# A change to a kernel

A Trainium2 kernel in raw Bass. Each change is traced through the code before it is run; then its result is given, and at the end why.

## The inputs

From the reference program:

~~~python
kernel_name = 'mk_adj_preln_d2_adj_r2_76f7c5'
~~~

The reference program's inputs, by name, type and shape:

~~~text
x: float32 [1354, 256]
adj: int32 [1354, 1354]
L0_gnn_a: float32 [512, 1]
L1_gnn_in_W: float32 [256, 256]
L1_gnn_in_b: float32 [256]
L1_gnn_out_W: float32 [256, 256]
L1_gnn_out_b: float32 [256]
L1_gnn_r_W: float32 [256, 768]
L1_gnn_r_b: float32 [256]
L1_gnn_z_W: float32 [256, 768]
L1_gnn_z_b: float32 [256]
L1_gnn_h_W: float32 [256, 768]
L1_gnn_h_b: float32 [256]
L1_gnn_o1_W: float32 [256, 256]
L1_gnn_o1_b: float32 [256]
L1_gnn_o2_W: float32 [256, 256]
L1_gnn_o2_b: float32 [256]
~~~

## The kernel

This version passes the check below.

~~~python
from contextlib import ExitStack
import concourse.bass as bass
from concourse import mybir
ALU = mybir.AluOpType
ACT = mybir.ActivationFunctionType
F32 = mybir.dt.float32
F32R = mybir.dt.float32r
I32 = mybir.dt.int32
P = 128
BANK = 512
STEPS = 5
EPS = 1e-5
NEG_BIG = 9000000000000000.0
SLOTS = 11264
Z, R, H = 0, 1, 2
def gat_ggnn_kernel(nc, x, adj, a, in_W, in_b, out_W, out_b, r_W, r_b, z_W, z_b, h_W, h_b,
                    o1_W, o1_b, o2_W, o2_b, out):
    N, DIM = x.shape
    assert DIM == 2 * P and N % 2 == 0
    NT = -(-N // P)
    LAST = N - (NT - 1) * P
    rows = [P] * (NT - 1) + [LAST]
    FT = NT - 1
    G3 = 3 * DIM
    TPC = BANK // P
    starts = list(range(0, N, BANK))
    chunks = [(c0, min(BANK, N - c0)) for c0 in starts]
    NC = len(chunks)
    LC = NC - 1
    assert NC == 3
    chunk_tiles = [[t for t in range(NT) if t * P // BANK == c] for c in range(NC)]
    early_tiles = [t for t in range(NT) if t * P // BANK < LC]
    late_tiles = chunk_tiles[LC]
    x1_dram = nc.dram_tensor("x1_scratch", (N, DIM), F32).ap()
    oT_dram = nc.dram_tensor("oT_scratch", (P, 4 * DIM), F32).ap()
    ctx = ExitStack()
    with ctx:
        base = -(-nc.sbuf_base // 32) * 32
        def place(name, shape, dtype, offset):
            words = 1
            for n in shape[1:]:
                words *= n
            offset += offset % 8
            assert base + offset + 4 * words <= nc.sbuf_usable_end, (name, offset)
            return nc.alloc_sbuf_tensor_at(name, shape, dtype, offset=base + offset, align_bytes=8), \
                offset + 4 * words
        A_rows, at = place("A_rows", [P, NT, N], F32R, 0)
        cols_at = at
        A_cols, at = place("A_cols", [P, NT, N], F32R, at)
        ident_r, at = place("ident_r", [P, P], F32R, at)
        degree_col, at = place("degree_col", [P, NT], F32, at)
        ones, at = place("ones", [P, P], F32R, at)
        beta, at = place("beta", [P, 2, 6], F32, at)
        gate_b, at = place("gate_b", [P, 6], F32, at)
        arena = at
        W_hi, at = place("W_hi", [P, 6, G3], F32R, arena)
        W_lo, at = place("W_lo", [P, 6, G3], F32R, at)
        nodes_at = at
        S_hi, lo_at = place("S_hi", [P, NT, DIM], F32R, nodes_at)
        S_lo, at = place("S_lo", [P, NT, DIM], F32R, lo_at)
        ST, at = place("ST", [P, 2, N], F32, at)
        uv_at = at
        UV_hi, at = place("UV_hi", [P, 4, BANK], F32R, at)
        UV_lo, at = place("UV_lo", [P, 4, BANK], F32R, at)
        SC_hi, at = place("SC_hi", [P, 2, BANK], F32R, at)
        SC_lo, at = place("SC_lo", [P, 2, BANK], F32R, at)
        tmp, at = place("tmp", [P, BANK], F32, at)
        degree_at = at
        DEG, at = place("DEG", [P, 2, N], F32, at)
        scores, at = place("scores", [P, 2, N], F32, arena)
        leaky_even, at = place("leaky_even", [P, N], F32, at)
        b_row, at = place("b_row", [P, N], F32, at)
        row_copy, _ = place("row_copy", [P, N], F32, at)
        centred, at = place("centred", [P, NT, DIM], F32, at)
        assert at <= nodes_at
        PT, at = place("PT", [P, 2, NT, P], F32, nodes_at)
        h, at = place("h", [P, NT, DIM], F32, lo_at)
        product, at = place("product", [P, NT, DIM], F32, nodes_at)
        W_f32, at = place("W_f32", [P, 6, G3], F32, uv_at)
        X, at = place("X", [P, NT, DIM], F32, at)
        assert at <= degree_at + 4 * N
        leaky_odd, at = place("leaky_odd", [P, N], F32, degree_at + 4 * N)
        leaky = [leaky_even, leaky_odd]
        at = uv_at - 4 * chunks[LC][1]
        stats, at = place("stats", [P, NT, 6], F32, at)
        mean_var, at = place("mean_var", [P, NT, 2], F32, at)
        std, at = place("std", [P, NT], F32, at)
        neg_mean, at = place("neg_mean", [P, NT], F32, at)
        rstd, at = place("rstd", [P, NT], F32, at)
        newton, at = place("newton", [P, NT], F32, at)
        a_col, at = place("a_col", [P, NT], F32, at)
        b_col, at = place("b_col", [P, NT], F32, at)
        row_max, at = place("row_max", [P, NT], F32, at)
        neg_max, at = place("neg_max", [P, NT], F32, at)
        row_sum, at = place("row_sum", [P, NT], F32, at)
        warm, at = place("warm", [P, 2], F32, at)
        inv_sum, at = place("inv_sum", [P, NT], F32, at)
        assert at <= uv_at
        gate_nat, at = place("gate_nat", [P, 3, 2, G3], F32, cols_at)
        gate_T, at = place("gate_T", [P, 4, G3], F32, at)
        msg_nat, at = place("msg_nat", [P, 2, 2, DIM], F32, at)
        msg_bias, at = place("msg_bias", [P, 2, DIM], F32, at)
        bias_product, at = place("bias_product", [P, 12, DIM], F32, at)
        a_bc, at = place("a_bc", [P, 2, DIM], F32, at)
        o_nat, at = place("o_nat", [P, 2, 2, DIM], F32, at)
        oT_out, at = place("oT_out", [P, 2, 2, DIM], F32, at)
        assert at <= 2 * cols_at
        o_T, at = place("o_T", [P, 2, 2, DIM], F32, 0)
        o1_bias, at = place("o1_bias", [P, 2], F32, at)
        o2_bias, at = place("o2_bias", [P, DIM], F32, at)
        x1_back, at = place("x1_back", [P, NT, DIM], F32, at)
        result, at = place("result", [P, NT, DIM], F32, at)
        assert at <= cols_at
        YT, at = place("YT", [P, 2, N], F32, cols_at)
        def f32(ap):
            return ap.bitcast(F32)
        ident = f32(ident_r[:, :])
        uvp = ctx.enter_context(nc.psum_tensor("uvp", [P, 4, BANK], F32))
        gp = ctx.enter_context(nc.psum_tensor("gp", [P, 4, BANK], F32))
        def sem(name):
            return ctx.enter_context(nc.semaphore(name))
        a_in, msg_in, bias_in, gate_b_in = sem("a_in"), sem("msg_in"), sem("bias_in"), sem("gate_b_in")
        x_in = [sem(f"x_in{q}") for q in range(NC)]
        gate_in = [sem(f"gate_in{g}") for g in range(3)]
        adj_in = [sem(f"adj_in{t}") for t in range(NT)]
        o_nat_in, oT_stored = sem("o_nat_in"), sem("oT_stored")
        x1_out, o_in, x1_in, result_out = sem("x1_out"), sem("o_in"), sem("x1_in"), sem("result_out")
        ident_ready = sem("ident_ready")
        var_ready, std_ready = sem("var_ready"), sem("std_ready")
        mean_ready, centred_ready = sem("mean_ready"), sem("centred_ready")
        b_ready, b_full, b_copied, a_ready = sem("b_ready"), sem("b_full"), sem("b_copied"), sem("a_ready")
        wt_full, wt_copied = sem("wt_full"), sem("wt_copied")
        fused_full, fused_copied = sem("fused_full"), sem("fused_copied")
        beta_ready, h_ready, late_h_ready = sem("beta_ready"), sem("h_ready"), sem("late_h_ready")
        row_summed, row_summed_odd = sem("row_summed"), sem("row_summed_odd")
        at_full, at_copied = sem("at_full"), sem("at_copied")
        leaky_ready, score_ready, prob_ready = sem("leaky_ready"), sem("score_ready"), sem("prob_ready")
        pt_full, pt_copied = sem("pt_full"), sem("pt_copied")
        att_full, x1_ready = sem("att_full"), sem("x1_ready")
        w_hi_ready, w_ready = sem("w_hi_ready"), sem("w_ready")
        ln2_ready, ln2_T_full, st_ready = (sem(n) for n in
                                                        ("ln2_ready", "ln2_T_full", "st_ready"))
        degree_full, degree_ready = sem("degree_full"), sem("degree_ready")
        uv_full, uv_hi, uv_ready = sem("uv_full"), sem("uv_hi"), sem("uv_ready")
        sc_ready = sem("sc_ready")
        r_full, r_sum, r_act, r_used, rs_ready = (sem(n) for n in
                                                  ("r_full", "r_sum", "r_act", "r_used", "rs_ready"))
        z_full, z_sum, z_act = sem("z_full"), sem("z_sum"), sem("z_act")
        h_full, h_sum, h_act = sem("h_full"), sem("h_sum"), sem("h_act")
        updated = sem("updated")
        t_full, t_hi, t_ready = sem("t_full"), sem("t_hi"), sem("t_ready")
        oT_full, oT_copied, y_full, y_ready = sem("oT_full"), sem("oT_copied"), sem("y_full"), sem("y_ready")
        r_out_full, x1b_ready, result_ready = sem("r_out_full"), sem("x1b_ready"), sem("result_ready")
        dve_done, loop_done = sem("dve_done"), sem("loop_done")
        pool_done = sem("pool_done")
        b_banks = [uvp[:, 2, :], uvp[:, 3, :], gp[:, 1, :]]
        y_banks = [uvp[:, 2, :], uvp[:, 3, :], uvp[:, 0, :], uvp[:, 1, :], gp[:, 0, :], gp[:, 1, :]]
        out_banks = [gp[:, 2, :], gp[:, 3, :], uvp[:, 2, :], uvp[:, 3, :]]
        ln2_banks = [gp[:, 0, :], gp[:, 1, :], gp[:, 2, :], uvp[:, 3, :], gp[:, 3, :], uvp[:, 0, :]]
        fills = [list(range(q, min(q + TPC, NT))) for q in range(0, NT, TPC)]
        NF = len(fills)
        H_SPLIT = 3
        block = ctx.enter_context(nc.Block())
        @block.sync
        def _(sp):
            gates = ((Z, z_W, z_b), (R, r_W, r_b), (H, h_W, h_b))
            for q in range(NC):
                t0, t1 = chunk_tiles[q][0], min(chunk_tiles[q][-1] + 1, FT)
                sp.dma_start(X[:, t0:t1, :],
                             x[t0 * P:t1 * P, :].rearrange("(t p) d -> p t d", p=P)).then_inc(x_in[q], 16)
                if q == 0:
                    sp.dma_start(a_bc[:, :, :].rearrange("p k d -> p (k d)"),
                                 a.rearrange("k o -> o k").to_broadcast([P, 2 * DIM])).then_inc(a_in, 16)
                if q == LC:
                    sp.dma_start(X[0:LAST, FT, :], x[FT * P:N, :]).then_inc(x_in[LC], 16)
                    for k, w in enumerate((in_W, out_W)):
                        sp.dma_start(msg_nat[:, k, :, :], w.rearrange("(c p) k -> p c k", p=P)).then_inc(msg_in, 16)
                g, w, _ = gates[q]
                sp.dma_start(gate_nat[:, g, :, :], w.rearrange("(c p) k -> p c k", p=P)).then_inc(gate_in[g], 16)
            for k, b in enumerate((in_b, out_b)):
                sp.dma_start(msg_bias[:, k, :], b.rearrange("(o m) -> o m", o=1).to_broadcast([P, DIM])).then_inc(bias_in, 16)
            with nc.allow_non_contiguous_dma(reason="256 biases, one to a partition"):
                for g, _, b in gates:
                    sp.dma_start(gate_b[:, 2 * g:2 * g + 2], b.rearrange("(c p) -> p c", p=P)).then_inc(gate_b_in, 16)
            for k, w in enumerate((o1_W, o2_W)):
                sp.dma_start(o_nat[:, k, :, :], w.rearrange("(c p) k -> p c k", p=P)).then_inc(o_nat_in, 16)
            sp.wait_ge(oT_copied, 2)
            sp.dma_start(oT_dram, oT_out[:, :, :, :].rearrange("p k c m -> p (k c m)")).then_inc(oT_stored, 16)
            for t in range(NT):
                sp.wait_ge(x1_ready, t + 1)
                sp.dma_start(x1_dram[t * P:t * P + rows[t], :], X[0:rows[t], t, :]).then_inc(x1_out, 16)
            sp.wait_ge(uv_full, 4 * NC * STEPS)
            sp.wait_ge(oT_stored, 16)
            sp.dma_start(o_T[:, :, :, :].rearrange("p k c m -> p (k c m)"), oT_dram).then_inc(o_in, 16)
            with nc.allow_non_contiguous_dma(reason="256 biases, one to a partition"):
                sp.dma_start(o1_bias[:, :], o1_b.rearrange("(c p) -> p c", p=P)).then_inc(o_in, 16)
            sp.dma_start(o2_bias[:, :], o2_b.rearrange("(o m) -> o m", o=1).to_broadcast([P, DIM])).then_inc(x1_in, 16)
            sp.dma_start(x1_back[:, 0:FT, :], x1_dram[0:FT * P, :].rearrange("(t p) d -> p t d", p=P)).then_inc(x1_in, 16)
            sp.dma_start(x1_back[0:LAST, FT, :], x1_dram[FT * P:N, :]).then_inc(x1_in, 16)
            n = 0
            for t in range(0, NT, 2):
                n += 1
                sp.wait_ge(result_ready, min(t + 2, NT))
                if t + 1 < FT:
                    sp.dma_start(out[t * P:(t + 2) * P, :].rearrange("(t p) d -> p t d", p=P),
                                 result[:, t:t + 2, :]).then_inc(result_out, 16)
                else:
                    sp.dma_start(out[t * P:t * P + rows[t], :], result[0:rows[t], t, :]).then_inc(result_out, 16)
                    if t + 1 < NT:
                        n += 1
                        sp.dma_start(out[FT * P:N, :], result[0:LAST, FT, :]).then_inc(result_out, 16)
            sp.wait_ge(result_out, 16 * n)
            sp.wait_ge(x1_out, 16 * NT)
        @block.gpsimd
        def _(pool):
            pool.memset(ident, 0.0).then_inc(pool_done, 1)
            pool.wait_ge(pool_done, 1)
            pool.affine_select(out=ident_r[:, :], in_=ident, compare_op=ALU.not_equal, fill=1.0,
                               base=0, pattern=[[-1, P]], channel_multiplier=1).then_inc(ident_ready, 1)
            pool.memset(f32(ones[:, :]), 1.0).then_inc(ident_ready, 1)
            pool.wait_ge(gate_in[H], 16)
            for t in range(NT):
                pool.dma_start(A_rows[0:rows[t], t, :], adj[t * P:t * P + rows[t], :]).then_inc(adj_in[t], 16)
        @block.scalar
        def _(act):
            act.wait_ge(ident_ready, 2)
            act.activation(warm[:, 0:1], f32(ones[:, 0:1]), ACT.Sqrt)
            def gate_blocks(g):
                for pair in range(3):
                    f = 3 * g + pair
                    act.wait_ge(wt_full, f + 1)
                    dst = gate_T if pair < 2 else W_f32
                    kk = 2 * pair if pair < 2 else 4
                    act.activation(dst[:, kk:kk + 2, g * DIM:(g + 1) * DIM],
                                   gp[:, f % 4, :].rearrange("p (k m) -> p k m", k=2), ACT.Copy).then_inc(wt_copied, 1)
            for c in range(NC):
                act.wait_ge(mean_ready, c + 1)
                for t in chunk_tiles[c]:
                    act.activation(centred[0:rows[t], t, :], X[0:rows[t], t, :], ACT.Relu,
                                   bias=neg_mean[0:rows[t], t:t + 1]).then_inc(centred_ready, 1)
                if c == LC:
                    act.wait_ge(var_ready, 1)
                    act.activation(std[:, :], mean_var[:, :, 1], ACT.Sqrt).then_inc(std_ready, 1)
                if c < LC:
                    gate_blocks(c)
            act.activation(warm[:, 1:2], f32(ones[:, 0:1]), ACT.Exp)
            def fused(f):
                act.wait_ge(fused_full, f + 1)
                if f < 4:
                    act.activation(W_f32[:, f, 0:BANK], uvp[:, f, :], ACT.Copy).then_inc(fused_copied, 1)
                else:
                    act.activation(W_f32[:, f - 4, BANK:G3], gp[:, f - 4, 0:G3 - BANK],
                                   ACT.Copy).then_inc(fused_copied, 1)
            def leaky_scores(t):
                if t == 1:
                    act.wait_ge(a_ready, 2)
                if t >= 2:
                    act.wait_ge(score_ready, t - 1)
                act.activation(leaky[t % 2][0:rows[t], :], b_row[0:rows[t], :], ACT.Identity,
                               bias=a_col[0:rows[t], t:t + 1]).then_inc(leaky_ready, 1)
            def scale_h(tiles):
                for t in tiles:
                    p = rows[t]
                    act.activation(h[0:p, t, :], centred[0:p, t, :], ACT.Identity,
                                   scale=rstd[0:p, t:t + 1]).then_inc(h_ready, 1)
            fused(0)
            fused(1)
            for q, tiles in enumerate(fills):
                n = min(N, (tiles[-1] + 1) * P) - tiles[0] * P
                act.wait_ge(b_full, q + 1)
                act.activation(b_row[:, tiles[0] * P:tiles[0] * P + n], b_banks[q][:, 0:n], ACT.Copy).then_inc(b_copied, 1)
            act.wait_ge(b_copied, NF)
            act.wait_ge(a_ready, 1)
            leaky_scores(0)
            gate_blocks(H)
            fused(2)
            scale_h(range(H_SPLIT))
            fused(3)
            for k in range(2):
                act.wait_ge(oT_full, k + 1)
                act.activation(oT_out[:, k, :, :], uvp[:, k, :].rearrange("p (c m) -> p c m", c=2),
                               ACT.Copy).then_inc(oT_copied, 1)
            leaky_scores(1)
            def columns(t):
                p = rows[t]
                for q, tiles in enumerate(fills):
                    act.wait_ge(at_full, NF * t + q + 1)
                    full = [k for k in tiles if k < FT]
                    last = act.activation(A_cols[:, full[0]:full[-1] + 1, t * P:t * P + p],
                                          gp[:, q, 0:len(full) * P].rearrange("p (k i) -> p k i", i=P)[:, :, 0:p],
                                          ACT.Copy)
                    if FT in tiles:
                        last = act.activation(A_cols[0:LAST, FT, t * P:t * P + p],
                                              gp[0:LAST, q, (FT - tiles[0]) * P:(FT - tiles[0]) * P + p],
                                              ACT.Copy)
                    last.then_inc(at_copied, 1)
            def probabilities(t):
                p = rows[t]
                act.wait_ge(score_ready, t + 1)
                act.activation(scores[0:p, t % 2, :], scores[0:p, t % 2, :], ACT.Exp,
                               bias=neg_max[0:p, t:t + 1],
                               accum_out=row_sum[0:p, t:t + 1]).then_inc(prob_ready, 1)
            def add_up_rows(t):
                p = rows[t]
                if t == 0:
                    act.wait_ge(h_ready, H_SPLIT)
                    act.wait_ge(late_h_ready, 1)
                else:
                    act.wait_ge(row_summed, t // 2)
                act.activation(row_copy[0:p, :], f32(A_rows[0:p, t, :]), ACT.Copy,
                               accum_out=degree_col[0:p, t:t + 1]).then_inc(row_summed, 1)
            assert NT % 2
            probabilities(0)
            for t in range(NT):
                p = rows[t]
                if t >= 2:
                    act.wait_ge(att_full, t - 1)
                for q, tiles in enumerate(fills):
                    act.wait_ge(pt_full, NF * t + q + 1)
                    full = [k for k in tiles if k < FT]
                    last = act.activation(PT[:, t % 2, full[0]:full[-1] + 1, 0:p],
                                          uvp[:, q, 0:len(full) * P].rearrange("p (k i) -> p k i", i=P)[:, :, 0:p],
                                          ACT.Copy)
                    if FT in tiles:
                        last = act.activation(PT[0:LAST, t % 2, FT, 0:p],
                                              uvp[0:LAST, q, (FT - tiles[0]) * P:(FT - tiles[0]) * P + p],
                                              ACT.Copy)
                    last.then_inc(pt_copied, 1)
                if t == 0:
                    for f in range(4, 8):
                        fused(f)
                else:
                    if t == 1:
                        act.wait_ge(beta_ready, 12)
                        act.wait_ge(oT_stored, 16)
                    columns(t - 1)
                if t + 2 < NT:
                    leaky_scores(t + 2)
                if t + 1 < NT:
                    probabilities(t + 1)
                if t % 2 and t >= 3:
                    add_up_rows(t - 3)
            add_up_rows(NT - 3)
            add_up_rows(NT - 1)
            act.wait_ge(row_summed, 1)
            act.activation(warm[:, 0:1], f32(ones[:, 0:1]), ACT.Sqrt)
            columns(NT - 1)
            act.wait_ge(var_ready, 2)
            act.activation(std[:, :], mean_var[:, :, 1], ACT.Sqrt).then_inc(std_ready, 1)
            act.wait_ge(pt_full, NF * NT)
            act.wait_ge(score_ready, NT)
            for g in range(3):
                act.activation(W_hi[:, :, g * DIM:(g + 1) * DIM], W_f32[:, :, g * DIM:(g + 1) * DIM],
                               ACT.Copy).then_inc(w_hi_ready, 1)
            for c, (c0, n) in enumerate(chunks):
                act.wait_ge(degree_full, c + 1)
                act.activation(DEG[:, 1, c0:c0 + n], uvp[:, c, 0:n], ACT.Copy).then_inc(degree_ready, 1)
            for f in range(2 * NC):
                c, m = divmod(f, 2)
                c0, n = chunks[c]
                bank = ln2_banks[f][:, 0:n]
                act.wait_ge(ln2_T_full, f + 1)
                act.activation(ST[:, m, c0:c0 + n], bank, ACT.Relu).then_inc(st_ready, 1)
            act.wait_ge(w_ready, 3)
            act.wait_ge(degree_full, 2 * NC)
            act.wait_ge(x1_out, 16 * NT)
            for c, (c0, n) in enumerate(chunks):
                act.activation(DEG[:, 0, c0:c0 + n], gp[:, c, 0:n], ACT.Copy).then_inc(degree_ready, 1)
            with act.Fori(0, STEPS) as step:
                def state_hi(k, bank, t0, count, p):
                    act.wait_ge(t_full, step * 6 + k + 1)
                    act.activation(S_hi[0:p, t0:t0 + count, :],
                                   bank[0:p, 0:count * DIM].rearrange("p (t d) -> p t d", d=DIM),
                                   ACT.Copy).then_inc(t_hi, 1)
                state_hi(0, gp[:, 2, :], late_tiles[0], len(late_tiles) - 1, P)
                state_hi(1, gp[:, 3, :], FT, 1, LAST)
                for c, (c0, n) in enumerate(chunks):
                    for b in range(4):
                        act.wait_ge(uv_full, step * 12 + 4 * c + b + 1)
                        act.activation(UV_hi[:, b, 0:n], uvp[:, b, 0:n], ACT.Copy).then_inc(uv_hi, 1)
                    for m in range(2):
                        act.wait_ge(r_sum, step * 6 + 2 * c + m + 1)
                        act.activation(gp[:, m, 0:n], gp[:, m, 0:n], ACT.Sigmoid,
                                       bias=gate_b[:, 2 * R + m:2 * R + m + 1]).then_inc(r_act, 1)
                    if c == LC:
                        for k in range(4):
                            state_hi(2 + k, uvp[:, k, :], 2 * k, 2, P)
                    for m in range(2):
                        act.wait_ge(z_sum, step * 6 + 2 * c + m + 1)
                        act.activation(gp[:, 2 + m, 0:n], gp[:, 2 + m, 0:n], ACT.Sigmoid,
                                       bias=gate_b[:, 2 * Z + m:2 * Z + m + 1]).then_inc(z_act, 1)
                    for m in range(2):
                        act.wait_ge(h_sum, step * 6 + 2 * c + m + 1)
                        act.activation(gp[:, m, 0:n], gp[:, m, 0:n], ACT.Tanh,
                                       bias=gate_b[:, 2 * H + m:2 * H + m + 1]).then_inc(h_act, 1)
            act.wait_ge(o_in, 32)
            for f in range(2 * NC):
                c, m = divmod(f, 2)
                c0, n = chunks[c]
                act.wait_ge(y_full, f + 1)
                act.activation(YT[:, m, c0:c0 + n], y_banks[f][:, 0:n], ACT.Tanh,
                               bias=o1_bias[:, m:m + 1]).then_inc(y_ready, 1)
        @block.vector
        def _(dve):
            chain = [0]
            def then(instruction):
                chain[0] += 1
                instruction.then_inc(dve_done, 1)
                dve.wait_ge(dve_done, chain[0])
            def statistics(tiles):
                for t in tiles:
                    last = dve.bn_stats(stats[0:rows[t], t, :], X[0:rows[t], t, :])
                then(last)
                for t in tiles:
                    last = dve.bn_aggr(mean_var[0:rows[t], t, :], stats[0:rows[t], t, :])
                return last
            def deviation():
                dve.tensor_scalar(mean_var[:, :, 1], mean_var[:, :, 1], EPS, None, ALU.add).then_inc(var_ready, 1)
            def reciprocal_deviation(turn):
                dve.wait_ge(std_ready, turn)
                then(dve.reciprocal(rstd[:, :], std[:, :]))
                then(dve.tensor_tensor(newton[:, :], rstd[:, :], rstd[:, :], ALU.mult))
                then(dve.tensor_tensor(newton[:, :], newton[:, :], mean_var[:, :, 1], ALU.mult))
                then(dve.tensor_scalar(newton[:, :], newton[:, :], -0.5, 1.5, ALU.mult, ALU.add))
                then(dve.tensor_tensor(rstd[:, :], rstd[:, :], newton[:, :], ALU.mult))
            def apply_a(half, col, t):
                p = rows[t]
                return dve.tensor_tensor_reduce(product[0:p, t, :], centred[0:p, t, :], a_bc[0:p, half, :], 1.0, 0.0,
                                                ALU.mult, ALU.add, col[0:p, t:t + 1])
            def normalise(t):
                p = rows[t]
                return dve.tensor_scalar(h[0:p, t, :], X[0:p, t, :], mean_var[0:p, t, 0:1], rstd[0:p, t:t + 1],
                                         ALU.subtract, ALU.mult)
            def penalty(t):
                p = rows[t]
                s = scores[0:p, t % 2, :]
                dve.wait_ge(adj_in[t], 16)
                if t >= 2:
                    dve.wait_ge(pt_full, NF * (t - 1))
                then(dve.tensor_scalar(s, f32(A_rows[0:p, t, :]), 0.0, NEG_BIG, ALU.is_le, ALU.mult))
            def score(t):
                p = rows[t]
                s = scores[0:p, t % 2, :]
                dve.wait_ge(leaky_ready, t + 1)
                then(dve.scalar_tensor_tensor(leaky[t % 2][0:p, :], leaky[t % 2][0:p, :], 0.01, leaky[t % 2][0:p, :],
                                              ALU.mult, ALU.max))
                then(dve.tensor_tensor_reduce(s, leaky[t % 2][0:p, :], s, 1.0, -3.0e38,
                                              ALU.subtract, ALU.max, row_max[0:p, t:t + 1]))
                dve.tensor_scalar(neg_max[0:p, t:t + 1], row_max[0:p, t:t + 1], -1.0, None,
                                  ALU.mult).then_inc(score_ready, 1)
            def residual(t):
                p = rows[t]
                bank = uvp[0:p, 3, 0:DIM] if t % 2 == 0 else gp[0:p, 3, 0:DIM]
                dve.wait_ge(prob_ready, t + 1)
                then(dve.reciprocal(inv_sum[0:p, t:t + 1], row_sum[0:p, t:t + 1]))
                dve.wait_ge(att_full, t + 1)
                last = dve.scalar_tensor_tensor(X[0:p, t, :], bank, inv_sum[0:p, t:t + 1], X[0:p, t, :],
                                                ALU.mult, ALU.add)
                last.then_inc(x1_ready, 1)
                dve.wait_ge(x1_ready, t + 1)
                return statistics([t])
            dve.memset(a_col[:, :], 0.0)
            dve.memset(b_col[:, :], 0.0)
            then(dve.memset(mean_var[:, :, :], 1.0))
            def apply_b(c):
                for t in chunk_tiles[c]:
                    dve.wait_ge(centred_ready, t + 1)
                    last = apply_a(1, b_col, t)
                return last
            dve.wait_ge(a_in, 16)
            for c, tiles in enumerate(chunk_tiles):
                dve.wait_ge(x_in[c], 32 if c == LC else 16)
                then(statistics(tiles))
                dve.tensor_scalar(neg_mean[:, tiles[0]:tiles[-1] + 1], mean_var[:, tiles[0]:tiles[-1] + 1, 0], -1.0,
                                  None, ALU.mult).then_inc(mean_ready, 1)
                if c == LC:
                    deviation()
                if c >= 1:
                    apply_b(c - 1)
            then(apply_b(LC))
            reciprocal_deviation(1)
            dve.tensor_tensor(b_col[:, :], b_col[:, :], rstd[:, :], ALU.mult).then_inc(b_ready, 1)
            dve.wait_ge(b_ready, 1)
            then(apply_a(0, a_col, 0))
            dve.tensor_tensor(a_col[:, 0:1], a_col[:, 0:1], rstd[:, 0:1], ALU.mult).then_inc(a_ready, 1)
            for t in range(1, NT):
                last = apply_a(0, a_col, t)
            then(last)
            dve.tensor_tensor(a_col[:, 1:NT], a_col[:, 1:NT], rstd[:, 1:NT], ALU.mult).then_inc(a_ready, 1)
            penalty(0)
            score(0)
            for t in range(H_SPLIT, NT):
                p = rows[t]
                last = dve.tensor_scalar(h[0:p, t, :], centred[0:p, t, :], rstd[0:p, t:t + 1], None, ALU.mult)
            last.then_inc(late_h_ready, 1)
            penalty(1)
            score(1)
            dve.wait_ge(bias_in, 32)
            for g in range(3):
                dve.wait_ge(gate_in[g], 16)
                for k in range(2):
                    for m in range(2):
                        i = 2 * g + m
                        dve.tensor_tensor_reduce(bias_product[:, 6 * k + i, :], gate_nat[:, g, m, k * DIM:(k + 1) * DIM],
                                                 msg_bias[:, k, :], 1.0, 0.0, ALU.mult, ALU.add,
                                                 beta[:, k, i:i + 1]).then_inc(beta_ready, 1)
            for t in range(NT):
                p = rows[t]
                if 1 <= t < NT - 1:
                    penalty(t + 1)
                    score(t + 1)
                if t >= 1:
                    residual(t - 1)
                if t >= 2 and t % 2 == 0:
                    dve.reduce_sum(degree_col[:, t - 1:t], f32(A_rows[:, t - 1, :]),
                                   mybir.AxisListType.X).then_inc(row_summed_odd, 1)
            then(residual(NT - 1))
            deviation()
            reciprocal_deviation(2)
            dve.wait_ge(att_full, NT)
            for t in range(NT):
                normalise(t).then_inc(ln2_ready, 1)
            early = len(early_tiles)
            dve.wait_ge(ln2_ready, early)
            then(dve.tensor_scalar(S_hi[:, 0:early, :], h[:, 0:early, :], 0.0, None, ALU.max))
            dve.wait_ge(ln2_T_full, 2 * LC)
            dve.scalar_tensor_tensor(S_lo[:, 0:early, :], h[:, 0:early, :], 0.0, f32(S_hi[:, 0:early, :]),
                                     ALU.max, ALU.subtract).then_inc(t_ready, 1)
            for g in range(3):
                cols = slice(g * DIM, (g + 1) * DIM)
                dve.wait_ge(w_hi_ready, g + 1)
                dve.tensor_tensor(W_lo[:, :, cols], W_f32[:, :, cols], f32(W_hi[:, :, cols]),
                                  ALU.subtract).then_inc(w_ready, 1)
            dve.wait_ge(w_ready, 3)
            dve.wait_ge(x1_out, 16 * NT)
            dve.wait_ge(st_ready, 2 * NC)
            dve.memset(tmp[0:1, 0:2], 0.0).then_inc(updated, 1)
            with dve.Fori(0, STEPS) as step:
                links = [0]
                per_step = 13 * NC
                def link(instruction):
                    links[0] += 1
                    instruction.then_inc(loop_done, 1)
                    dve.wait_ge(loop_done, step * per_step + links[0])
                def split_chunk(c):
                    c0, n = chunks[c]
                    link(dve.tensor_copy(SC_hi[:, :, 0:n], ST[:, :, c0:c0 + n]))
                    dve.tensor_tensor(SC_lo[:, :, 0:n], ST[:, :, c0:c0 + n], f32(SC_hi[:, :, 0:n]),
                                      ALU.subtract).then_inc(sc_ready, 1)
                def state_lo(k, bank, t0, count, p):
                    dve.wait_ge(t_hi, step * 6 + k + 1)
                    dve.tensor_tensor(S_lo[0:p, t0:t0 + count, :],
                                      bank[0:p, 0:count * DIM].rearrange("p (t d) -> p t d", d=DIM),
                                      f32(S_hi[0:p, t0:t0 + count, :]), ALU.subtract).then_inc(t_ready, 1)
                def add_degrees(full, sums, g, b0, c):
                    c0, n = chunks[c]
                    for m in range(2):
                        bank = gp[:, b0 + m, 0:n]
                        dve.wait_ge(full, step * 6 + 2 * c + m + 1)
                        if c == 0 and g == R and m == 0:
                            dve.wait_ge(degree_ready, 2 * NC)
                        link(dve.scalar_tensor_tensor(bank, DEG[:, 0, c0:c0 + n], beta[:, 0, 2 * g + m:2 * g + m + 1],
                                                      bank, ALU.mult, ALU.add))
                        dve.scalar_tensor_tensor(bank, DEG[:, 1, c0:c0 + n], beta[:, 1, 2 * g + m:2 * g + m + 1],
                                                 bank, ALU.mult, ALU.add).then_inc(sums, 1)
                split_chunk(0)
                state_lo(0, gp[:, 2, :], late_tiles[0], len(late_tiles) - 1, P)
                state_lo(1, gp[:, 3, :], FT, 1, LAST)
                for c, (c0, n) in enumerate(chunks):
                    for b in range(4):
                        dve.wait_ge(uv_hi, step * 12 + 4 * c + b + 1)
                        dve.tensor_tensor(UV_lo[:, b, 0:n], uvp[:, b, 0:n], f32(UV_hi[:, b, 0:n]),
                                          ALU.subtract).then_inc(uv_ready, 1)
                    add_degrees(r_full, r_sum, R, 0, c)
                    for m in range(2):
                        dve.wait_ge(r_act, step * 6 + 2 * c + m + 1)
                        if m == 1:
                            dve.wait_ge(rs_ready, step * 6 + 2 * c + 1)
                        ins = dve.tensor_tensor(tmp[:, 0:n], gp[:, m, 0:n], ST[:, m, c0:c0 + n], ALU.mult)
                        ins.then_inc(r_used, 1)
                        dve.wait_ge(r_used, step * 6 + 2 * c + m + 1)
                        link(dve.tensor_copy(SC_hi[:, m, 0:n], tmp[:, 0:n]))
                        dve.tensor_tensor(SC_lo[:, m, 0:n], tmp[:, 0:n], f32(SC_hi[:, m, 0:n]),
                                          ALU.subtract).then_inc(rs_ready, 1)
                    if c == LC:
                        for k in range(4):
                            state_lo(2 + k, uvp[:, k, :], 2 * k, 2, P)
                    add_degrees(z_full, z_sum, Z, 2, c)
                    add_degrees(h_full, h_sum, H, 0, c)
                    for m in range(2):
                        dve.wait_ge(h_act, step * 6 + 2 * c + m + 1)
                        if m == 0:
                            dve.wait_ge(rs_ready, step * 6 + 2 * c + 2)
                        else:
                            dve.wait_ge(updated, step * 6 + 2 * c + 2)
                        link(dve.tensor_tensor(tmp[:, 0:n], gp[:, m, 0:n], ST[:, m, c0:c0 + n], ALU.subtract))
                        dve.wait_ge(z_act, step * 6 + 2 * c + m + 1)
                        link(dve.tensor_tensor(tmp[:, 0:n], gp[:, 2 + m, 0:n], tmp[:, 0:n], ALU.mult))
                        dve.tensor_tensor(ST[:, m, c0:c0 + n], ST[:, m, c0:c0 + n], tmp[:, 0:n],
                                          ALU.add).then_inc(updated, 1)
                    dve.wait_ge(updated, step * 6 + 2 * c + 3)
                    if c < LC:
                        split_chunk(c + 1)
                assert links[0] == per_step
            dve.wait_ge(x1_in, 48)
            for t in range(NT):
                p = rows[t]
                last = dve.tensor_tensor(x1_back[0:p, t, :], x1_back[0:p, t, :], o2_bias[0:p, :], ALU.add)
            last.then_inc(x1b_ready, 1)
            dve.wait_ge(x1b_ready, 1)
            for t in range(NT):
                p = rows[t]
                dve.wait_ge(r_out_full, t + 1)
                dve.tensor_tensor(result[0:p, t, :], out_banks[t % 4][0:p, 0:DIM], x1_back[0:p, t, :],
                                  ALU.add).then_inc(result_ready, 1)
        @block.tensor
        def _(pe):
            pe.wait_ge(ident_ready, 2)
            def gate_blocks(g):
                pe.wait_ge(gate_in[g], 16)
                for pair in range(3):
                    f = 3 * g + pair
                    if f >= 4:
                        pe.wait_ge(wt_copied, f - 3)
                    for kk in range(2):
                        for m in range(2):
                            k0 = (2 * pair + kk) * P
                            last = pe.transpose(gp[:, f % 4, kk * DIM + m * P:kk * DIM + (m + 1) * P],
                                                gate_nat[:, g, m, k0:k0 + P], ident)
                    last.then_inc(wt_full, 1)
            def fuse(kt, bank, c0, n):
                k, half = divmod(kt, 2)
                for tt in range(2):
                    last = pe.matmul(bank[:, kt, 0:n], msg_nat[:, k, tt, half * P:(half + 1) * P],
                                     gate_T[:, 2 * k + tt, c0:c0 + n], start=(tt == 0), stop=(tt == 1))
                last.then_inc(fused_full, 1)
            assert (Z, R, H) == (0, 1, 2) and 2 * DIM == BANK
            gate_blocks(Z)
            gate_blocks(R)
            pe.wait_ge(msg_in, 32)
            pe.wait_ge(wt_copied, 6)
            fuse(0, uvp, 0, BANK)
            fuse(1, uvp, 0, BANK)
            pe.wait_ge(b_ready, 1)
            for q, tiles in enumerate(fills):
                for t in tiles:
                    p = rows[t]
                    last = pe.matmul(b_banks[q][:, (t - tiles[0]) * P:(t - tiles[0]) * P + p],
                                     b_col[0:p, t:t + 1].to_broadcast([p, P]), f32(ident_r[0:p, 0:p]),
                                     start=True, stop=True)
                last.then_inc(b_full, 1)
            gate_blocks(H)
            pe.wait_ge(b_copied, NF)
            fuse(2, uvp, 0, BANK)
            fuse(3, uvp, 0, BANK)
            pe.wait_ge(o_nat_in, 32)
            pe.wait_ge(fused_copied, 2)
            for k in range(2):
                for c in range(2):
                    for m in range(2):
                        last = pe.transpose(uvp[:, k, c * DIM + m * P:c * DIM + (m + 1) * P],
                                            o_nat[:, k, m, c * P:(c + 1) * P], ident)
                last.then_inc(oT_full, 1)
            pe.wait_ge(wt_copied, 9)
            for kt in range(4):
                fuse(kt, gp, BANK, G3 - BANK)
            def transpose_adjacency(t):
                p = rows[t]
                pe.wait_ge(adj_in[t], 16)
                for q, tiles in enumerate(fills):
                    if t >= 1:
                        pe.wait_ge(at_copied, NF * (t - 1) + q + 1)
                    else:
                        pe.wait_ge(fused_copied, 5 + q)
                    for k in tiles:
                        last = pe.transpose(gp[0:rows[k], q, (k - tiles[0]) * P:(k - tiles[0]) * P + p].bitcast(F32R),
                                            A_rows[0:p, t, k * P:k * P + rows[k]], ident_r[0:p, 0:p])
                    last.then_inc(at_full, 1)
            pe.wait_ge(fused_copied, 4)
            pe.wait_ge(oT_copied, 2)
            for t in range(NT):
                p = rows[t]
                pe.wait_ge(prob_ready, t + 1)
                for q, tiles in enumerate(fills):
                    if t >= 1:
                        pe.wait_ge(pt_copied, NF * (t - 1) + q + 1)
                    for k in tiles:
                        last = pe.transpose(uvp[0:rows[k], q, (k - tiles[0]) * P:(k - tiles[0]) * P + p],
                                            scores[0:p, t % 2, k * P:k * P + rows[k]], f32(ident_r[0:p, 0:p]))
                    last.then_inc(pt_full, 1)
                if t >= 1:
                    transpose_adjacency(t - 1)
                if t >= 2:
                    pe.wait_ge(x1_ready, t - 1)
                elif t == 1:
                    pe.wait_ge(fused_copied, 8)
                bank = uvp[0:p, 3, 0:DIM] if t % 2 == 0 else gp[0:p, 3, 0:DIM]
                for k in range(NT):
                    if k % TPC == 0:
                        pe.wait_ge(pt_copied, NF * t + k // TPC + 1)
                    if t == 0 and k < H_SPLIT:
                        pe.wait_ge(h_ready, k + 1)
                    elif t == 0:
                        pe.wait_ge(late_h_ready, 1)
                    last = pe.matmul(bank, PT[0:rows[k], t % 2, k, 0:p], h[0:rows[k], k, :],
                                     start=(k == 0), stop=(k == NT - 1))
                last.then_inc(att_full, 1)
            transpose_adjacency(NT - 1)
            for c, (c0, n) in enumerate(chunks):
                pe.wait_ge(pt_copied, NF * (NT - 1) + c + 1)
                for t in range(NT):
                    last = pe.matmul(uvp[:, c, 0:n], ones[0:rows[t], :], A_rows[0:rows[t], t, c0:c0 + n],
                                     start=(t == 0), stop=(t == NT - 1))
                last.then_inc(degree_full, 1)
            for f in range(2 * NC):
                c, m = divmod(f, 2)
                bank = ln2_banks[f]
                if f < NF:
                    pe.wait_ge(at_copied, NF * (NT - 1) + f + 1)
                elif f < 5:
                    pe.wait_ge(x1_ready, NT)
                else:
                    pe.wait_ge(degree_ready, 1)
                for t in chunk_tiles[c]:
                    p = rows[t]
                    i0 = t * P - chunks[c][0]
                    pe.wait_ge(ln2_ready, t + 1)
                    last = pe.transpose(bank[:, i0:i0 + p], h[0:p, t, m * P:(m + 1) * P], f32(ident_r[0:p, 0:p]))
                last.then_inc(ln2_T_full, 1)
            pe.wait_ge(row_summed, -(-NT // 2))
            pe.wait_ge(row_summed_odd, NT // 2)
            for q, tiles in enumerate(fills):
                pe.wait_ge(st_ready, q + 1)
                for t in tiles:
                    p = rows[t]
                    last = pe.matmul(gp[:, q, (t - tiles[0]) * P:(t - tiles[0]) * P + p],
                                     degree_col[0:p, t:t + 1].to_broadcast([p, P]), f32(ident_r[0:p, 0:p]),
                                     start=True, stop=True)
                last.then_inc(degree_full, 1)
            pe.wait_ge(st_ready, 2 * NC)
            with pe.Fori(0, STEPS) as step:
                def propagate(b, c, tiles, first, final):
                    c0, n = chunks[c]
                    m = b % 2
                    A = A_cols if b < 2 else A_rows
                    for t in tiles:
                        p = rows[t]
                        for part in (S_hi, S_lo):
                            ins = pe.matmul(uvp[:, b, 0:n], part[0:p, t, m * P:(m + 1) * P], A[0:p, t, c0:c0 + n],
                                            start=(first and t == tiles[0] and part is S_hi),
                                            stop=(final and t == tiles[-1] and part is S_lo))
                    if final:
                        ins.then_inc(uv_full, 1)
                def transpose_state(bank, tiles, column=0):
                    for i, t in enumerate(tiles):
                        p = rows[t]
                        for m in range(2):
                            ins = pe.transpose(bank[0:p, i * DIM + m * P:i * DIM + (m + 1) * P],
                                               ST[:, m, t * P:t * P + p], ident)
                    ins.then_inc(t_full, 1)
                def gate(bank, n, g, m, operands, first, final):
                    cols = slice(g * DIM + m * P, g * DIM + (m + 1) * P)
                    for i, (kt, hi, lo) in enumerate(operands):
                        for j, (w, v) in enumerate(((W_hi, hi), (W_hi, lo), (W_lo, hi))):
                            ins = pe.matmul(bank, w[:, kt, cols], v, start=(first and i == 0 and j == 0),
                                            stop=(final and i == len(operands) - 1 and j == 2))
                    return ins
                pe.wait_ge(t_ready, step * 6 + 1)
                for b in range(3):
                    propagate(b, 0, early_tiles, True, False)
                pe.wait_ge(updated, step * 6 + 1)
                pe.wait_ge(degree_ready, 2 * NC)
                transpose_state(gp[:, 2, :], late_tiles[:-1])
                transpose_state(gp[:, 3, :], late_tiles[-1:])
                propagate(3, 0, early_tiles, True, False)
                pe.wait_ge(t_ready, step * 6 + 3)
                for c, (c0, n) in enumerate(chunks):
                    for b in range(4):
                        if c == 0:
                            propagate(b, 0, late_tiles, False, True)
                        else:
                            pe.wait_ge(uv_ready, step * 12 + 4 * (c - 1) + b + 1)
                            propagate(b, c, list(range(NT)), True, True)
                    state = [(4 + k, SC_hi[:, k, 0:n], SC_lo[:, k, 0:n]) for k in range(2)]
                    message = [(k, UV_hi[:, k, 0:n], UV_lo[:, k, 0:n]) for k in range(4)]
                    pe.wait_ge(sc_ready, step * 3 + c + 1)
                    if c == 0:
                        pe.wait_ge(w_ready, 3)
                    if c > 0:
                        pe.wait_ge(updated, step * 6 + 2 * c + 1)
                    for g, b0 in ((R, 0), (Z, 2)):
                        for m in range(2):
                            gate(gp[:, b0 + m, 0:n], n, g, m, state, True, False)
                    pe.wait_ge(uv_ready, step * 12 + 4 * (c + 1))
                    for m in range(2):
                        gate(gp[:, m, 0:n], n, R, m, message, False, True).then_inc(r_full, 1)
                    if c == LC:
                        for k in range(4):
                            transpose_state(uvp[:, k, :], [2 * k, 2 * k + 1])
                    for m in range(2):
                        gate(gp[:, 2 + m, 0:n], n, Z, m, message, False, True).then_inc(z_full, 1)
                    for m in range(2):
                        pe.wait_ge(r_used, step * 6 + 2 * c + m + 1)
                        gate(gp[:, m, 0:n], n, H, m, message, True, False)
                    pe.wait_ge(rs_ready, step * 6 + 2 * c + 2)
                    for m in range(2):
                        gate(gp[:, m, 0:n], n, H, m, state, False, True).then_inc(h_full, 1)
            pe.wait_ge(o_in, 32)
            pe.wait_ge(t_ready, 6 * STEPS + 1)
            for f in range(2 * NC):
                c, m = divmod(f, 2)
                c0, n = chunks[c]
                pe.wait_ge(updated, 6 * (STEPS - 1) + 2 * c + 3)
                for k in range(2):
                    last = pe.matmul(y_banks[f][:, 0:n], o_T[:, 0, k, m * P:(m + 1) * P], ST[:, k, c0:c0 + n],
                                     start=(k == 0), stop=(k == 1))
                last.then_inc(y_full, 1)
            for t in range(NT):
                p = rows[t]
                pe.wait_ge(y_ready, 2 * (t * P // BANK) + 2)
                if t >= 4:
                    pe.wait_ge(result_ready, t - 3)
                for k in range(2):
                    last = pe.matmul(out_banks[t % 4][0:p, 0:DIM], YT[:, k, t * P:t * P + p], o_T[:, 1, k, :],
                                     start=(k == 0), stop=(k == 1))
                last.then_inc(r_out_full, 1)
_INS = ['x', 'adj', 'L0_gnn_a', 'L1_gnn_in_W', 'L1_gnn_in_b', 'L1_gnn_out_W', 'L1_gnn_out_b', 'L1_gnn_r_W',
        'L1_gnn_r_b', 'L1_gnn_z_W', 'L1_gnn_z_b', 'L1_gnn_h_W', 'L1_gnn_h_b', 'L1_gnn_o1_W', 'L1_gnn_o1_b',
        'L1_gnn_o2_W', 'L1_gnn_o2_b']
def kernel(**inputs):
    import numpy as _np
    import concourse.bacc as _bacc
    from concourse import mybir as _mybir
    from concourse.bass_utils import run_bass_kernel_spmd as _run
    nc = _bacc.Bacc("TRN2", target_bir_lowering=False, num_devices=1, dynamic_dma_scratch_size=1024)
    arrays, args = {}, []
    for name in _INS:
        a = _np.ascontiguousarray(inputs[name])
        arrays[f"in_{name}_dram"] = a
        args.append(nc.dram_tensor(f"in_{name}_dram", a.shape, _mybir.dt.from_np(a.dtype), kind="ExternalInput").ap())
    args.append(nc.dram_tensor("out_0_dram", inputs['x'].shape, _mybir.dt.float32, kind="ExternalOutput").ap())
    gat_ggnn_kernel(nc, *args)
    r = _run(nc, [arrays], core_ids=[0])
    return r.results[0]["out_0_dram"]
~~~

## The check

Each version is built for the chip and then run in the instruction-level simulator with its race detector on. The run must end, and the outputs must be finite and agree with the reference within bounds. A version can fail by a data race, a semaphore race, a deadlock, NaN or inf, wrong values, a read of memory that it has not written, or a refusal by the build. The simulator fills memory that was never written with NaN and refuses most reads of bytes that still belong to an earlier tile. The race detector takes semaphore waits and drains, with what follows from them, as order. Queue order serves between TensorE's matmuls and transposes, except in the row-tile case below; on another engine it does not order a compute instruction's write after an earlier compute instruction's read, whatever the distance. It also counts as data races, when nothing orders them, two engines on one PSUM bank and 32-partition quadrant, reads included; two matmuls from different row tiles of one tiling mode into one bank and quadrant; and two Pool instructions in which different Q7 cores both read or both write the same 16 partitions, the cores being counted from each operand's start partition. A wait on an engine's compute instruction covers its earlier compute instructions. Most reads of SBUF or PSUM bytes last written under another tensor's name are refused, padding included.

## Change 1, to the kernel above

~~~diff
--- before.py
+++ after.py
@@ -81,6 +81,7 @@
         assert at <= degree_at + 4 * N
         leaky_odd, at = place("leaky_odd", [P, N], F32, degree_at + 4 * N)
         leaky = [leaky_even, leaky_odd]
+        oT_out, _ = place("oT_out", [P, 2, 2, DIM], F32, lo_at + NT * DIM * 4)
         at = uv_at - 4 * chunks[LC][1]
         stats, at = place("stats", [P, NT, 6], F32, at)
         mean_var, at = place("mean_var", [P, NT, 2], F32, at)
@@ -103,7 +104,6 @@
         bias_product, at = place("bias_product", [P, 12, DIM], F32, at)
         a_bc, at = place("a_bc", [P, 2, DIM], F32, at)
         o_nat, at = place("o_nat", [P, 2, 2, DIM], F32, at)
-        oT_out, at = place("oT_out", [P, 2, 2, DIM], F32, at)
         assert at <= 2 * cols_at
         o_T, at = place("o_T", [P, 2, 2, DIM], F32, 0)
         o1_bias, at = place("o1_bias", [P, 2], F32, at)
@@ -171,14 +171,14 @@
                 if q == 0:
                     sp.dma_start(a_bc[:, :, :].rearrange("p k d -> p (k d)"),
                                  a.rearrange("k o -> o k").to_broadcast([P, 2 * DIM])).then_inc(a_in, 16)
+                    for k, b in enumerate((in_b, out_b)):
+                        sp.dma_start(msg_bias[:, k, :], b.rearrange("(o m) -> o m", o=1).to_broadcast([P, DIM])).then_inc(bias_in, 16)
                 if q == LC:
                     sp.dma_start(X[0:LAST, FT, :], x[FT * P:N, :]).then_inc(x_in[LC], 16)
                     for k, w in enumerate((in_W, out_W)):
                         sp.dma_start(msg_nat[:, k, :, :], w.rearrange("(c p) k -> p c k", p=P)).then_inc(msg_in, 16)
                 g, w, _ = gates[q]
                 sp.dma_start(gate_nat[:, g, :, :], w.rearrange("(c p) k -> p c k", p=P)).then_inc(gate_in[g], 16)
-            for k, b in enumerate((in_b, out_b)):
-                sp.dma_start(msg_bias[:, k, :], b.rearrange("(o m) -> o m", o=1).to_broadcast([P, DIM])).then_inc(bias_in, 16)
             with nc.allow_non_contiguous_dma(reason="256 biases, one to a partition"):
                 for g, _, b in gates:
                     sp.dma_start(gate_b[:, 2 * g:2 * g + 2], b.rearrange("(c p) -> p c", p=P)).then_inc(gate_b_in, 16)
@@ -332,7 +332,6 @@
                 else:
                     if t == 1:
                         act.wait_ge(beta_ready, 12)
-                        act.wait_ge(oT_stored, 16)
                     columns(t - 1)
                 if t + 2 < NT:
                     leaky_scores(t + 2)
@@ -355,6 +354,7 @@
             for c, (c0, n) in enumerate(chunks):
                 act.wait_ge(degree_full, c + 1)
                 act.activation(DEG[:, 1, c0:c0 + n], uvp[:, c, 0:n], ACT.Copy).then_inc(degree_ready, 1)
+            act.wait_ge(oT_stored, 16)
             for f in range(2 * NC):
                 c, m = divmod(f, 2)
                 c0, n = chunks[c]
@@ -467,8 +467,19 @@
                     dve.wait_ge(centred_ready, t + 1)
                     last = apply_a(1, b_col, t)
                 return last
+            def bias_of_gate(g):
+                dve.wait_ge(gate_in[g], 16)
+                for k in range(2):
+                    for m in range(2):
+                        i = 2 * g + m
+                        dve.tensor_tensor_reduce(bias_product[:, 6 * k + i, :], gate_nat[:, g, m, k * DIM:(k + 1) * DIM],
+                                                 msg_bias[:, k, :], 1.0, 0.0, ALU.mult, ALU.add,
+                                                 beta[:, k, i:i + 1]).then_inc(beta_ready, 1)
             dve.wait_ge(a_in, 16)
+            dve.wait_ge(bias_in, 32)
             for c, tiles in enumerate(chunk_tiles):
+                if c == 1:
+                    bias_of_gate(Z)
                 dve.wait_ge(x_in[c], 32 if c == LC else 16)
                 then(statistics(tiles))
                 dve.tensor_scalar(neg_mean[:, tiles[0]:tiles[-1] + 1], mean_var[:, tiles[0]:tiles[-1] + 1, 0], -1.0,
@@ -495,15 +506,8 @@
             last.then_inc(late_h_ready, 1)
             penalty(1)
             score(1)
-            dve.wait_ge(bias_in, 32)
-            for g in range(3):
-                dve.wait_ge(gate_in[g], 16)
-                for k in range(2):
-                    for m in range(2):
-                        i = 2 * g + m
-                        dve.tensor_tensor_reduce(bias_product[:, 6 * k + i, :], gate_nat[:, g, m, k * DIM:(k + 1) * DIM],
-                                                 msg_bias[:, k, :], 1.0, 0.0, ALU.mult, ALU.add,
-                                                 beta[:, k, i:i + 1]).then_inc(beta_ready, 1)
+            bias_of_gate(R)
+            bias_of_gate(H)
             for t in range(NT):
                 p = rows[t]
                 if 1 <= t < NT - 1:
~~~

### Trace

1. The hunks in order.
 - `oT_out` moves to `lo_at + NT * DIM * 4` with its end discarded.
 - The old `oT_out` placement behind `o_nat`, in the `A_cols` bytes, is removed.
 - On SP, the two `msg_bias` DMAs (`bias_in`) move to trip q == 0, behind `a_bc`.
 - On ACT, `act.wait_ge(oT_stored, 16)` leaves the t == 1 branch.
 - On ACT, the same wait appears before the six Relu copies into `ST`.
 - On DVE, `bias_of_gate(g)` is defined, `wait_ge(bias_in, 32)` comes early, and gate Z is done at c == 1 (`bias_product`, `beta`, `beta_ready`).
 - On DVE, the old triple loop becomes `bias_of_gate(R)` and `bias_of_gate(H)`.

2. Shapes. NC == 3, and `state_hi` takes 4 pairs of early tiles, so there are 8 early tiles. `late_tiles[:-1]` must be non-empty and fit one bank of 512 words at 256 per tile, and NT is odd, so NT = 11. N is even, between 1282 and 1408, and LAST = N - 1280.

3. Which bytes does the new `oT_out` cover? `S_lo` and `h` start at `lo_at` and take 11 * 256 * 4 = 11264 bytes. `ST` starts directly behind, at `lo_at + 11264`, with 8N bytes. `oT_out` is 2 * 2 * 256 * 4 = 4096 bytes, so it covers `ST[:, 0, 0:1024]` in bytes. `arena` follows 44N-byte tensors (N even), an 8-rounded `ones`, 48 and 24 bytes, so every start here is a multiple of 8 and `place` adds nothing. `h` ends exactly where `oT_out` begins.

4. Does another early tensor share those 4096 bytes? `PT` is 2 * 11 * 128 * 4 = 11264 bytes at `nodes_at`, and `product` has the same size and start; both end at `lo_at`. `centred` is held by `assert at <= nodes_at`. The small tensors start at `uv_at - 4 * chunks[LC][1]`, which is 8N - 4(N - 1024) = 4N + 4096 bytes into `ST`, above 4096. `W_f32` starts at `uv_at` with `X` directly behind it, and `leaky_odd` lies further on. The region's only users are `oT_out` and `ST`.

5. Lifetime of `oT_out`. ACT writes both k halves, all 128 partitions, each with `.then_inc(oT_copied, 1)`. SP runs `sp.wait_ge(oT_copied, 2)` before the DMA that reads it, which adds 16 to `oT_stored`. No other name writes the bytes between, so the DMA reads what was written under `oT_out`.

6. Could an `ST` write overtake that DMA read? The first writer of `ST` is `act.activation(ST[:, m, c0:c0 + n], bank, ACT.Relu)`, and the added `act.wait_ge(oT_stored, 16)` stands directly before that loop. The Trainium skill's DMA page says the full 16 means that all data has landed, so the read has ended too. DVE writes `ST` only in the Fori, after `st_ready` reaches 6, which those Relus produce. The overwrite is ordered.

7. Is every byte of `ST` written under its own name before a read? f = 0..5 covers m = 0, 1 and chunks of 512, 512 and N - 1024 columns, on all 128 partitions. PE's degree matmuls wait on `st_ready` but read `degree_col`; PE and DVE first read `ST` after `st_ready` 6. No old `oT_out` word remains visible.

8. Can the moved wait hang? SP reaches the `oT_dram` store after loads that wait for nothing, then needs `oT_copied` 2. ACT produces that before `leaky_scores(1)`, long before the new wait. PE feeds it through `oT_full` after `o_nat_in` and `fused_copied` 2. SP's later `x1_ready` waits follow the store. No cycle forms.

9. What did the removed t == 1 wait protect? `columns(0)` writes over the `A_cols` bytes, where these loader tensors lie:
 - `gate_nat`: PE's reads end at `wt_full` 9, which ACT waited for in `gate_blocks(H)`. DVE's reads end at `beta_ready` 12, still waited for.
 - `gate_T` and `msg_nat`: PE's fuse reads end at `fused_full` 8, waited for by `fused(4..7)` at t == 0.
 - `o_nat`: PE's transposes end at `oT_full` 2, waited for by ACT before writing `oT_out`.
 - `a_bc`: `apply_a` is earlier on DVE than the last `beta_ready` increment.
 - `msg_bias` and `bias_product`: covered by `beta_ready` 12.

 The DMA writes into these are each awaited by a reader (`gate_in`, `msg_in`, `o_nat_in`, `a_in`, `bias_in`) ahead of those increments. `oT_out` was the only one needing `oT_stored`, and it has left.

10. Does another access lean on that wait? `gate_b_in` has no printed wait, and `gate_b` is read by the loop Sigmoids. The three `gate_b` DMAs still precede the `oT_dram` store on SP, and ACT still passes `oT_stored` 16, then `x1_out` 16 * 11, before the Fori. The order the reads had before is kept, because only the wait's position ahead of them shifts.

11. The early bias work. `bias_in` receives 16 + 16 at q == 0 and DVE waits for the full 32. At c == 1, `bias_of_gate(Z)` waits `gate_in[0]` 16, issued in the same q == 0 trip. Both DMAs depend on no engine, so there is no stall cycle. It reads `gate_nat[:, 0]` and `msg_bias`, and writes `bias_product` slots 0, 1, 6, 7 and `beta[:, 0:2, 0:2]`, all in SBUF with fp32 operands starting at partition 0. PE's transposes of the same `gate_nat` are reads only.

12. Neighbours on DVE. Before it is the `neg_mean` write with `mean_ready`; after it, `statistics` of chunk 1. They share no bytes with `bias_product` or `beta`. `then` counts only its own `dve_done` increments, so the four added instructions do not disturb `chain`. `product` is at `nodes_at`, far from `bias_product`.

13. Counting `beta_ready`: Z gives 4, R gives 8, H gives 12. ACT's single wait is 12, met only by the last H instruction, and one engine makes all the increments. R and H run after `score(1)`, which needs `leaky_scores(1)`; ACT issues that before reaching t == 1. Slots are i = 2, 3 for R and 4, 5 for H, at 6k + i, so all 12 are written once. `beta` is read in the loop after many `then` waits on later DVE instructions.

14. Space: the `A_cols` arena shrinks by 4096 bytes, so `assert at <= 2 * cols_at` only loosens. The new address lies inside `ST`. `at` is not altered by the new line, since its end goes to `_`, and is reassigned next.

15. Weighing. No step leaves an open fault. The riskiest new access is the `ST` Relu write over bytes that the `oT_dram` store reads, and the added `act.wait_ge(oT_stored, 16)` before that loop closes it. The early release of `columns(0)` is closed by `beta_ready` 12 with `oT_full` and `fused_full`. The forecast is that the check is passed.

Verdict before the run: it passes the check (chance of passing: 94 in 100).

### Result

The version passed the check.

## Why change 1 passed

A near version failed with a data race:

~~~text
RaceCondition: Single-core race (core 0)
WRITE(msg_bias_94) without proper synchronization with prior op WRITE(msg_bias_94) that updates bias_in to 16, but this WRITE only waited on bias_in >= 0. Both are SDMA packets (numbered per (queue, engine) ring, over the whole run, in the order their producers registered them): prior is packets on HWDGE queue of SP (qSPDynamicHW) engines 0,1,2,3,4,5,6,7,8,9,10,11,12,13,14,15 (#2 on engine 0); current is packets on HWDGE queue of SP (qSPDynamicHW) engines 0,1,2,3,4,5,6,7,8,9,10,11,12,13,14,15 (#6 on engine 0): same ring (engine 0), but no packet from #2 up to (not including) #6 carries DMB or  [cut]
[cut]
~~~

From that version to this one:

~~~diff
--- before.py
+++ after.py
@@ -82,4 +82,5 @@
         leaky_odd, at = place("leaky_odd", [P, N], F32, degree_at + 4 * N)
         leaky = [leaky_even, leaky_odd]
+        oT_out, _ = place("oT_out", [P, 2, 2, DIM], F32, lo_at + NT * DIM * 4)
         at = uv_at - 4 * chunks[LC][1]
         stats, at = place("stats", [P, NT, 6], F32, at)
@@ -104,5 +105,4 @@
         a_bc, at = place("a_bc", [P, 2, DIM], F32, at)
         o_nat, at = place("o_nat", [P, 2, 2, DIM], F32, at)
-        oT_out, at = place("oT_out", [P, 2, 2, DIM], F32, at)
         assert at <= 2 * cols_at
         o_T, at = place("o_T", [P, 2, 2, DIM], F32, 0)
@@ -172,6 +172,6 @@
                     sp.dma_start(a_bc[:, :, :].rearrange("p k d -> p (k d)"),
                                  a.rearrange("k o -> o k").to_broadcast([P, 2 * DIM])).then_inc(a_in, 16)
-                for k, b in enumerate((in_b, out_b)):
-                    sp.dma_start(msg_bias[:, k, :], b.rearrange("(o m) -> o m", o=1).to_broadcast([P, DIM])).then_inc(bias_in, 16)
+                    for k, b in enumerate((in_b, out_b)):
+                        sp.dma_start(msg_bias[:, k, :], b.rearrange("(o m) -> o m", o=1).to_broadcast([P, DIM])).then_inc(bias_in, 16)
                 if q == LC:
                     sp.dma_start(X[0:LAST, FT, :], x[FT * P:N, :]).then_inc(x_in[LC], 16)
@@ -333,5 +333,4 @@
                     if t == 1:
                         act.wait_ge(beta_ready, 12)
-                        act.wait_ge(oT_stored, 16)
                     columns(t - 1)
                 if t + 2 < NT:
@@ -356,4 +355,5 @@
                 act.wait_ge(degree_full, c + 1)
                 act.activation(DEG[:, 1, c0:c0 + n], uvp[:, c, 0:n], ACT.Copy).then_inc(degree_ready, 1)
+            act.wait_ge(oT_stored, 16)
             for f in range(2 * NC):
                 c, m = divmod(f, 2)
~~~

The change could most easily have broken in where the two `msg_bias` loads sit. In the passing version `for k, b in enumerate((in_b, out_b)):` stands under `if q == 0:`, so it runs once. That gives two DMAs to disjoint slices `msg_bias[:, k, :]`, with `bias_in` ending at 32.

In the near version the same loop stood one level out, in the body of `for q in range(NC)`, so it ran on all three trips: six DMAs, each slice written three times, 96 increments in all. The message fits. On the SP ring, counting from 0, X is #0, `a_bc` #1, `msg_bias` k = 0 #2, k = 1 #3, `gate_nat` #4, the next X #5, and #6 is `msg_bias` k = 0 again. That write "only waited on bias_in >= 0".

The deciding rule comes from the message, and the Trainium skill's DMA page agrees: two DMAs on one engine and queue are not ordered in their writes, and the order that a kernel author has is a wait on the completion semaphore. SP waited on nothing between them.

The rest holds too. The old `oT_stored` wait was needed only for `oT_out` in the `A_cols` bytes. It now stands directly before the Relus that write `ST`, which covers `oT_out`'s new bytes.

On a chip. No chip run of this version is shown, and a pass in the simulator leaves that open.

The trace in hindsight. The forecast was right. Step 11 decided it: "`bias_in` receives 16 + 16 at q == 0" is the count that the near version breaks. The trace did not name the repeated write as a risk, and step 15 ranked the `ST` overwrite as riskiest instead; that place is closed by the moved wait. Step 10 leans on SP issue order ("still precede the `oT_dram` store") for the `gate_b` loads, which have no wait of their own, and does not name the rule that makes this hold. By the Trainium skill's DMA page a DMA's semaphore increment is a strongly ordered write, which lands only after every earlier write from that DMA engine. The `gate_b` loads and the store each span 128 partitions, which the page splits over all 16 engines, so `oT_stored` 16 covers those loads.

To carry over. When a DMA load is moved into a Python loop, check its indentation and count how often it is issued: each extra trip rewrites the same bytes with no wait between and raises the semaphore past the count its reader waits for.
